# A change to a kernel

A Trainium2 kernel in Tile. Each change is traced through the code before it is run; then its result is given, and at the end why.

## The inputs

The reference program's inputs, by name, type and shape:

~~~text
L0_attn_x: float32 [4, 1024, 256]
L0_attn_Wqkvg: float32 [1024, 256]
L0_attn_bqkvg: float32 [1024]
L0_attn_wave_frequency: float32 [16]
L0_attn_wave_damping: float32 [16]
L0_attn_wave_phase: float32 [16]
L0_attn_field_coupling: float32 [16, 16]
L0_attn_Wout: float32 [256, 256]
L0_attn_bout: float32 [256]
L0_ffn_w_gate: float32 [704, 256]
L0_ffn_w_up: float32 [704, 256]
L0_ffn_w_down: float32 [256, 704]
L1_attn_w_qkv: float32 [256, 768]
L1_attn_w_out: float32 [256, 256]
L1_attn_b_out: float32 [256]
L1_ffn_Wr: float32 [256, 8]
L1_ffn_Wg: float32 [8, 256, 512]
L1_ffn_Wu: float32 [8, 256, 512]
L1_ffn_Wd: float32 [8, 512, 256]
L1_ffn_Sg: float32 [256, 512]
L1_ffn_Su: float32 [256, 512]
L1_ffn_Sd: float32 [512, 256]
~~~

## The kernel

This version passes the check below. Parts that the changes do not touch are left out, as marked.

~~~python
from contextlib import ExitStack
import concourse.bass as bass
import concourse.tile as tile
from concourse import mybir
from concourse.masks import make_identity
F32 = mybir.dt.float32
FR = mybir.dt.float32r
BF = mybir.dt.bfloat16
I32 = mybir.dt.int32
U32 = mybir.dt.uint32
AF = mybir.ActivationFunctionType
ALU = mybir.AluOpType
AX = mybir.AxisListType
PSUM = bass.MemoryType.PSUM
DRAM = bass.MemoryType.DRAM
P = 128
T = 4096
NB = 4
NS = 1024
D = 256
H = 16
HD = 16
G = 512
I = 704
NE = 8
ED = 512
TWO_PI = 6.283185307179586
PI = 3.141592653589793
def _split_2pi():
    import numpy as np
    c1 = np.float32(6.28125)
    c2 = np.float32(TWO_PI - 6.28125)
    c2 = np.frombuffer((np.frombuffer(c2.tobytes(), np.uint32) & np.uint32(0xFFFFF000)).tobytes(), np.float32)[0]
    c3 = np.float32(TWO_PI - float(c1) - float(c2))
    return float(c1), float(c2), float(c3)
class Net:
    def __init__(self, tc, ctx, a, out):
        self.tc, self.nc, self.a, self.out = tc, tc.nc, a, out
        self.ctx = ctx
        self.const = ctx.enter_context(tc.tile_pool(name="const", bufs=1))
        self.dram = ctx.enter_context(tc.tile_pool(name="dram", bufs=1, space=DRAM))
        self.ps = None
        self.n = 0
    def nm(self, s):
        self.n += 1
        return f"{s}_{self.n}"
    def mm(self, dt=F32):
        return self.ps.tile([P, 512], dt, tag="mm", name=self.nm("mm"))
    def mm3(self, out, wh, wl, xh, xl, first, last):
        nc = self.nc
        nc.tensor.matmul(out, wh, xh, start=first, stop=False)
        nc.tensor.matmul(out, wl, xh, start=False, stop=False)
        nc.tensor.matmul(out, wh, xl, start=False, stop=last)
    def split(self, hi, lo, src, he="act", le="dve"):
        nc = self.nc
        if he == "act":
            nc.scalar.activation(hi, src, AF.Copy)
        elif he == "dve":
            nc.vector.tensor_copy(hi, src)
        eng = nc.vector if le == "dve" else nc.gpsimd
        eng.tensor_tensor(lo, src, hi.bitcast(F32), ALU.subtract)
    def setup(self):
        nc = self.nc
        c = self.const
        self.ident = c.tile([P, P], F32, name="ident")
        make_identity(nc, self.ident)
        self.mhalf = c.tile([P, 8], F32, name="mhalf")
        nc.gpsimd.memset(self.mhalf, -0.5)
    def load_split(self, pool, ap, n, name, ring):
        nc = self.nc
        hi = pool.tile([P, 2, n], FR, name=name + "h")
        lo = pool.tile([P, 2, n], FR, name=name + "l")
        step = min(n, 512)
# ... lines 74 to 81 left out
    def layernorm(self, pool, xs, sums, n, dve=False):
        nc = self.nc
        t = lambda tag: pool.tile([P, n], F32, tag=tag, bufs=2, name=self.nm(tag))
        nm, ss, rs, nb = t("ln_nm"), t("ln_ss"), t("ln_rs"), t("ln_nb")
        nc.vector.tensor_scalar(nm, sums, -1.0 / D, None, ALU.mult)
        for j in range(n):
            jk = pool.tile([P, D], BF, tag="ln_jk", bufs=2, name=self.nm("ln_jk"))
            nc.scalar.activation(jk, xs[j], AF.Square, bias=nm[:, j : j + 1], accum_out=ss[:, j : j + 1])
        nc.vector.tensor_scalar(rs, ss, 1.0 / D, 1e-5, ALU.mult, ALU.add)
        if dve:
            rs = self.rsqrt(t, rs)
        else:
            nc.gpsimd.tensor_tensor(rs, rs, self.mhalf[:, :n], ALU.pow)
        nc.vector.tensor_tensor(nb, nm, rs, ALU.mult)
        for j in range(n):
            nc.scalar.activation(xs[j], xs[j], AF.Identity, bias=nb[:, j : j + 1], scale=rs[:, j : j + 1])
    def rsqrt(self, t, v):
        V = self.nc.vector
        y, h, q = t("rq_y"), t("rq_h"), t("rq_q")
        yi = y.bitcast(I32)
        V.tensor_scalar(yi, v.bitcast(I32), 1, None, ALU.logical_shift_right)
        V.tensor_scalar(yi, yi, -1.0, float(0x5F3759DF), ALU.mult, ALU.add)
        V.tensor_scalar(h, v, -0.5, None, ALU.mult)
        for _ in range(3):
            V.tensor_tensor(q, y, y, ALU.mult)
            V.tensor_tensor(q, q, h, ALU.mult)
            V.scalar_tensor_tensor(y, q, 1.5, y, ALU.add, ALU.mult)
        return y
    def resid(self, x, ps, sums, j, scale=1.0):
        self.nc.vector.scalar_tensor_tensor(x, ps, scale, x, ALU.mult, ALU.add, accum_out=sums[:, j : j + 1])
    def wave_tables(self, wp, wtp):
# ... lines 113 to 115 left out
        MAGIC = 1.5 * 2.0**23
        w = wtp
        if True:
            par = w.tile([P, 3], F32, name="par")
            nc.sync.dma_start(out=par, in_=a["wavepar"])
            ti = w.tile([P, 64], I32, name="ti")
            nc.gpsimd.iota(ti, pattern=[[1, 64]], base=0, channel_multiplier=64)
            nc.vector.tensor_scalar(ti, ti, 511, None, ALU.bitwise_and)
            tf = w.tile([P, 64], F32, name="tf")
            nc.vector.tensor_copy(tf, ti)
            om = par[:, 0:1]
            omh = w.tile([P, 1], F32, name="omh")
            oml = w.tile([P, 1], F32, name="oml")
            nc.vector.tensor_scalar(omh.bitcast(U32), om.bitcast(U32), 0xFFFFF000, None, ALU.bitwise_and)
            nc.vector.tensor_tensor(oml, om, omh, ALU.subtract)
            def t(name):
                return w.tile([P, 64], F32, name=name)
# ... lines 133 to 135 left out
            def rounded(dst, src):
                nc.vector.tensor_scalar(dst, src, 1.0 / TWO_PI, MAGIC, ALU.mult, ALU.add)
                nc.vector.tensor_scalar(dst, dst, MAGIC, None, ALU.subtract)
            def reduce2pi(dst, src):
                nc.vector.scalar_tensor_tensor(dst, n, -C1, src, ALU.mult, ALU.add)
                nc.vector.scalar_tensor_tensor(dst, n, -C2, dst, ALU.mult, ALU.add)
                nc.vector.scalar_tensor_tensor(dst, n, -C3, dst, ALU.mult, ALU.add)
# ... lines 143 to 156 left out
            scr = self.dram.tile([4, 16, 512], F32, name="tabs")
            for i, o in enumerate(outs):
                nc.sync.dma_start(out=scr[i].rearrange("h (j u) -> (h j) u", u=64), in_=o)
            for i, nm in enumerate(("cw", "sw", "cp", "sp")):
                for cc in range(2):
                    tb = wp.tile([P, 512], F32, name=f"tab_{nm}{cc}")
                    nc.sync.dma_start(out=tb, in_=scr[i, cc * 8 : cc * 8 + 8, None, :].broadcast_to([8, 16, 512]))
                    tabs[nm, cc] = tb
            ed = w.tile([P, 1], F32, name="ed")
            nc.scalar.activation(ed, par[:, 1:2], AF.Exp)
            nc.vector.tensor_scalar(ed, ed, 1.0, None, ALU.add)
            aq = w.tile([P, 1], F32, name="aq")
            nc.vector.reciprocal(aq, ed)
            lna = w.tile([P, 1], F32, name="lna")
# ... lines 171 to 175 left out
            sm = w.tile([P, 1], F32, name="sm")
            nc.vector.tensor_reduce(sm, ka, AX.X, ALU.add, apply_absolute_value=True)
            rsel = w.tile([P, 16], F32, name="rsel")
# ... lines 179 to 183 left out
            nrm = w.tile([16, 1], F32, name="nrm")
            nc.vector.tensor_scalar(nrm, pn[:16, :1], 1e-8, None, ALU.max)
            rn = w.tile([16, 1], F32, name="rn")
            nc.vector.reciprocal(rn, nrm)
            fc = w.tile([16, 16], F32, name="fc")
            nc.sync.dma_start(out=fc, in_=a["field_coupling"])
            mx = w.tile([16, 1], F32, name="mx")
            nc.vector.tensor_reduce(mx, fc, AX.X, ALU.max, negate=True)
            ef = w.tile([16, 16], F32, name="ef")
            es = w.tile([16, 1], F32, name="es")
            nc.scalar.activation(ef, fc, AF.Exp, bias=mx, accum_out=es)
            ei = w.tile([16, 1], F32, name="ei")
# ... lines 196 to 199 left out
            ct = w.tile([16, 16], F32, name="ct")
            nc.vector.tensor_scalar(ct, pt[:16, :16], rn, 0.5, ALU.mult, ALU.mult)
            esel = w.tile([16, 256], F32, name="esel")
# ... lines 203 to 205 left out
            dm = w.tile([P, 16], I32, name="dm")
            nc.gpsimd.iota(dm, pattern=[[-1, 16]], base=16, channel_multiplier=1)
            nc.vector.tensor_scalar(dm, dm, 15, None, ALU.bitwise_and)
            dmf = w.tile([P, 16], F32, name="dmf")
# ... lines 210 to 212 left out
            for kc in range(2):
                pm = self.mm()
                nc.tensor.matmul(pm[:, :16], esel[:, kc * P : (kc + 1) * P], ct, start=True, stop=True)
                m16 = w.tile([P, 16], F32, name=f"m16_{kc}")
                nc.vector.tensor_copy(m16, pm[:, :16])
                m = w.tile([P, 256], F32, name=f"m_{kc}")
# ... lines 219 to 224 left out
                mh = wp.tile([P, 256], FR, name=f"cmh{kc}")
                ml = wp.tile([P, 256], FR, name=f"cml{kc}")
# ... lines 227 to 229 left out
            dpar = w.tile([P, 2], F32, name="dpar")
            nc.sync.dma_start(out=dpar, in_=a["damp2"])
            self.av = wp.tile([P, 2], F32, name="av")
            e2 = w.tile([P, 2], F32, name="e2")
# ... lines 234 to 237 left out
    def attn0_setup(self, wp, wk):
        nc, a = self.nc, self.a
        self.bq = wp.tile([P, 8], F32, name="bq")
        nc.sync.dma_start(out=self.bq, in_=a["bq2"])
        self.wqh = wp.tile([P, 2, 1024], FR, name="wqh")
        self.wql = wp.tile([P, 2, 1024], FR, name="wql")
        self.woh = wp.tile([P, 2, 256], FR, name="woh")
        self.wol = wp.tile([P, 2, 256], FR, name="wol")
        self.bgh = wp.tile([P, 2], F32, name="bgh")
        nc.vector.tensor_scalar(self.bgh, self.bq[:, 6:8], 0.5, None, ALU.mult)
        self.bo = wp.tile([P, 256], F32, name="bo")
        wq = a["WqkvgT"].rearrange("(c p) m -> p c m", p=P)
        wo = a["WoutT"].rearrange("(c p) m -> p c m", p=P)
        def part(dh, dl, src):
            raw = wk.tile([P, 512], F32, tag="t", bufs=self.tb, name=self.nm("st"))
            v = raw.rearrange("p (c n) -> p c n", c=2)
            nc.sync.dma_start(out=v, in_=src)
            self.split(dh, dl, v)
        ps = [
            lambda cs=slice(m * 256, (m + 1) * 256): part(self.wqh[:, :, cs], self.wql[:, :, cs], wq[:, :, cs]) for m in (1, 2, 0, 3)
        ]
        def last():
            part(self.woh, self.wol, wo)
            nc.sync.dma_start(out=self.bo, in_=a["bout"].to_broadcast([P, 256]))
        return ps + [last]
    def attn0_load(self, b, blk, wk):
        nc, a = self.nc, self.a
        t0 = b * NS + blk * 512
        xh = wk.tile([P, 2, 512], FR, tag="xh", bufs=2, name=self.nm("xh"))
        xl = wk.tile([P, 2, 512], FR, tag="xl", bufs=2, name=self.nm("xl"))
        src = a["xT"][:, t0 : t0 + 512].rearrange("(c p) t -> p c t", p=P)
        for kc in range(2):
            xr = wk.tile([P, 512], F32, tag="t", bufs=self.tb, name=self.nm("xr"))
            nc.sync.dma_start(out=xr, in_=src[:, kc, :])
            self.split(xh[:, kc, :], xl[:, kc, :], xr, le="pool" if b or not blk else "dve")
        self.a0[b, blk] = (xh, xl)
    def attn0_units(self, b, wk, X):
        nc, a = self.nc, self.a
        tt = lambda n: wk.tile([P, 512], F32, tag="t", bufs=self.tb, name=self.nm(n))
# ... lines 277 to 279 left out
        def proj(m, blk):
            xh, xl = self.a0[b, blk]
            ps = self.mm()
            for kc in range(2):
                ms = slice(m * P, (m + 1) * P)
                self.mm3(ps, self.wqh[:, kc, ms], self.wql[:, kc, ms], xh[:, kc, :], xl[:, kc, :], kc == 0, kc == 1)
            return ps
        def elu1(m, blk):
            ps = proj(m, blk)
            e, r, f = tt("e"), tt("r"), tt("f")
            nc.scalar.activation(e, ps, AF.Exp, bias=self.bq[:, m : m + 1])
            nc.scalar.activation(r, ps, AF.Relu, bias=self.bq[:, m : m + 1])
            nc.vector.scalar_tensor_tensor(f, e, 1.0, r, ALU.min, ALU.add)
            return f
        def kv(c, blk):
# ... lines 295 to 298 left out
            if blk == 1:
                s = wk.tile([P, 1], F32, tag=f"sb{c}", name=self.nm("sb"))
# ... lines 301 to 319 left out
            ch = wk.tile([P, 512], FR, tag=f"ch{c}", bufs=1, name=self.nm("ch"))
            cl = wk.tile([P, 512], FR, tag=f"cl{c}", bufs=1, name=self.nm("cl"))
            self.split(ch, cl, cv)
            sb["h", c], sb["l", c] = ch, cl
        def gate(blk):
            for c in range(2):
                qf = elu1(c, blk)
                pg = proj(6 + c, blk)
                tg = tt("tg")
                nc.scalar.activation(tg, pg, AF.Tanh, bias=self.bgh[:, c : c + 1], scale=0.5)
                q = wk.tile([P, 512], F32, tag="qg", bufs=5, name=self.nm("qg"))
                nc.vector.scalar_tensor_tensor(q, tg, 1.0, qf, ALU.add, ALU.mult)
                qg[blk, c] = q
        def couple():
            for mc in range(2):
# ... lines 335 to 338 left out
                fc = wk.tile([P, 1], F32, tag=f"fc{mc}", name=self.nm("fc"))
# ... lines 340 to 343 left out
                new = lambda tag: wk.tile([P, 512], FR, tag=tag, bufs=self.ob, name=self.nm("oh"))
# ... lines 345 to 351 left out
        def load(half):
            t0 = b * NS + half * 512
            c0 = t0 // P
            ins = nc.sync.dma_start(out=X[:, c0 : c0 + 4, :], in_=a["xN"][t0 : t0 + 512, :].rearrange("(j p) d -> p j d", p=P))
            self.tc.keep_in_program_order(ins)
            x = X[:, c0 : c0 + 4, :]
            nc.gpsimd.tensor_tensor(x, x, self.bo[:, None, :].broadcast_to([P, 4, 256]), ALU.add)
        def outp(half):
            c0 = (b * NS + half * 512) // P
            res = []
            sums = wk.tile([P, 4], F32, tag="sums", bufs=2, name=self.nm("sums"))
# ... lines 363 to 384 left out
    def quant(self, pool, src, shape, tag, bufs=2, xn_eng="dve", out_eng="dve", m_eng="act"):
# ... lines 386 to 389 left out
        nb = n // 16
        v = lambda t: t.rearrange("p (b k) -> p b k", k=16)
        bc = lambda t: t[:, :, None].broadcast_to([P, nb, 16])
        am = pool.tile([P, nb], F32, tag="am" + tag, bufs=bufs, name=self.nm("am"))
        nc.vector.tensor_reduce(am, v(src), AX.X, ALU.max, apply_absolute_value=True)
        ns = pool.tile([P, nb], F32, tag="ns" + tag, bufs=bufs, name=self.nm("ns"))
        nc.vector.tensor_scalar(ns, am, -1.0 / 6.0, -1e-12, ALU.mult, ALU.min)
        r = pool.tile([P, nb], F32, tag="rr" + tag, bufs=bufs, name=self.nm("rr"))
        nc.vector.reciprocal(r, ns)
        mxn = 704 if tag == "h" else n
        xn = pool.tile([P, mxn], F32, tag="xn" + tag, bufs=bufs, name=self.nm("xn"))
# ... lines 401 to 404 left out
        else:
            r2 = pool.tile([P, nb], F32, tag="r2" + tag, bufs=bufs, name=self.nm("r2"))
            nc.gpsimd.tensor_scalar(r2, r, shrink, 1.0, ALU.mult, ALU.mult)
            nc.gpsimd.tensor_tensor(v(xn), v(src), bc(r2), ALU.mult)
        m = pool.tile([P, mxn], F32, tag="qm" + tag, bufs=bufs, name=self.nm("qm"))
# ... lines 410 to 423 left out
    def ffn_setup(self, wp, st):
        nc, a = self.nc, self.a
        self.c0n = self.const.tile([P, 1], F32, name="c0n")
        nc.gpsimd.memset(self.c0n, -1.5 * 2.0**22)
        self.wgh = wp.tile([P, 2, 2, 704], FR, name="wgh")
        self.wgl = wp.tile([P, 2, 2, 704], FR, name="wgl")
        self.wdh = wp.tile([P, 6, 256], FR, name="wdh")
        self.wdl = wp.tile([P, 6, 256], FR, name="wdl")
        nc.vector.memset(self.wdh[0:64, 5, :].bitcast(F32), 0.0)
        nc.vector.memset(self.wdl[0:64, 5, :].bitcast(F32), 0.0)
        def up(gi, nm, part):
            wt = st.tile([P, 704], F32, tag="h", bufs=2, name=self.nm("w"))
# ... lines 436 to 452 left out
        def down(rt):
            w = st.tile([P, 704], F32, tag="h", bufs=2, name=self.nm("wd"))
# ... lines 455 to 469 left out
    def ffn_units(self, blk, wk, X):
        nc = self.nc
        st = {}
        def f1(j):
            x = X[:, blk * 4 + j, :]
            xq = self.quant(wk, x, [256], "x", xn_eng="pool", out_eng="pool")
            pt = self.mm()
            for kc in range(2):
                nc.tensor.transpose(pt[:, kc * P : (kc + 1) * P], xq[:, kc * P : (kc + 1) * P], self.ident)
            xh = wk.tile([P, 256], FR, tag="fxh", name=self.nm("fxh"))
            xl = wk.tile([P, 256], FR, tag="fxl", name=self.nm("fxl"))
            self.split(xh, xl, pt[:, :256])
            st["x", j] = (xh, xl)
        def f2(j):
            xh, xl = st["x", j]
            h = wk.tile([P, 704], F32, tag="h", bufs=2, name=self.nm("h"))
            for hf in range(2):
                cs = slice(hf * 352, (hf + 1) * 352)
                gu = []
                for gi, tag in enumerate(("G", "U")):
                    pg = self.gu.tile([P, 512], F32, tag=tag, name=self.nm(tag))
# ... lines 491 to 501 left out
        def f3(j):
            st["h", j] = self.quant(wk, st["h", j], [704], "h", xn_eng=self.hxn, m_eng=self.hm)
        def f4(j):
            h = st["h", j]
            hh = wk.tile([P, 6, P], FR, tag="hh", name=self.nm("hh"))
            hl = wk.tile([P, 6, P], FR, tag="hl", name=self.nm("hl"))
# ... lines 508 to 521 left out
            if j == 0:
                st["s"] = wk.tile([P, 4], F32, tag="sums", bufs=2, name=self.nm("sums"))
# ... lines 524 to 527 left out
    def fuse(self, wp, st, name, lT, r, mcs):
        nc = self.nc
        hi = wp.tile([P, 2, 256], FR, name=name + "h")
        lo = wp.tile([P, 2, 256], FR, name=name + "l")
        for mc in range(2):
            ps = self.mm()
            for kc in range(2):
                nc.tensor.matmul(ps[:, :256], lT(kc, mc), r(kc), start=kc == 0, stop=kc == 1)
            self.split(hi[:, mc, :], lo[:, mc, :], ps[:, :256])
        return hi, lo
    def attn1_setup(self, wp):
        nc, a = self.nc, self.a
        with self.tc.tile_pool(name="l1st", bufs=1, side="right", reuse_waits="tile") as st:
            wq = st.tile([P, 4, 256], F32, name="l1wq")
            nc.sync.dma_start(out=wq, in_=a["wqkvT"][0:512, :].rearrange("(c p) i -> p c i", p=P))
            wo = st.tile([P, 2, 256], F32, name="l1wo")
            nc.sync.dma_start(out=wo, in_=a["wout1"].rearrange("(c p) i -> p c i", p=P))
            ms = lambda mc: slice(mc * P, (mc + 1) * P)
            self.Ah, self.Al = self.fuse(wp, st, "A", lambda kc, mc: wq[:, kc, ms(mc)], lambda kc: wq[:, 2 + kc, :], 2)
            self.Bh, self.Bl = self.fuse(wp, st, "B", lambda kc, mc: wq[:, 2 + kc, ms(mc)], lambda kc: wo[:, kc, :], 2)
            self.bo1 = wp.tile([P, 256], F32, name="bo1")
            nc.sync.dma_start(out=self.bo1, in_=a["bout1"].to_broadcast([P, 256]))
            mf = st.tile([P, 256], F32, name="maskf")
            nc.gpsimd.memset(mf, 0.0)
            nc.gpsimd.affine_select(out=mf, in_=mf, pattern=[[-1, 256]], compare_op=ALU.is_ge, fill=-3.0e38, base=128, channel_multiplier=1)
            self.mask = wp.tile([P, 256], FR, name="mask")
            nc.vector.tensor_copy(self.mask, mf)
            self.identr = wp.tile([P, P], FR, name="identr")
            nc.vector.tensor_copy(self.identr, self.ident)
    def attn1_units(self, b, q, wk, X):
        nc = self.nc
        st = self.a1
        c0 = b * 8 + q * 4
        def prep():
            xh = wk.tile([P, 2, 640], FR, tag="x2h", bufs=2, name=self.nm("x2h"))
            xl = wk.tile([P, 2, 640], FR, tag="x2l", bufs=2, name=self.nm("x2l"))
            if q == 0:
                nc.gpsimd.memset(xh[:, :, 0:P].bitcast(F32), 0.0)
                nc.gpsimd.memset(xl[:, :, 0:P].bitcast(F32), 0.0)
            else:
                nc.gpsimd.tensor_copy(xh[:, :, 0:P], st["xh"][:, :, 512:640].bitcast(F32))
                nc.gpsimd.tensor_copy(xl[:, :, 0:P], st["xl"][:, :, 512:640].bitcast(F32))
            st["xh"], st["xl"] = xh, xl
            for kc in range(2):
                pt = self.mm()
                for j in range(4):
                    nc.tensor.transpose(pt[:, j * P : (j + 1) * P], X[:, c0 + j, kc * P : (kc + 1) * P], self.ident)
                self.split(xh[:, kc, P:640], xl[:, kc, P:640], pt)
            xb = X[:, c0 : c0 + 4, :]
            nc.gpsimd.tensor_tensor(xb, xb, self.bo1[:, None, :].broadcast_to([P, 4, 256]), ALU.add)
            yh = wk.tile([P, 2, 512], FR, tag="yh", bufs=1, name=self.nm("yh"))
            yl = wk.tile([P, 2, 512], FR, tag="yl", bufs=1, name=self.nm("yl"))
            for mc in range(2):
                py = self.mm()
                ms = slice(mc * P, (mc + 1) * P)
                for kc in range(2):
                    self.mm3(py, self.Ah[:, kc, ms], self.Al[:, kc, ms], xh[:, kc, P:640], xl[:, kc, P:640], kc == 0, kc == 1)
                self.split(yh[:, mc, :], yl[:, mc, :], py)
            st["y"] = (yh, yl)
        def sim(j):
            w = q * 4 + j
            xh, xl = st["xh"], st["xl"]
            yh, yl = st["y"]
            tk = slice(P + j * P, P + (j + 1) * P)
            pz = self.mm()
            o = pz[:, :256]
            for kc in range(2):
                nc.tensor.matmul(o, xh[:, kc, tk], self.Bh[:, kc, :], start=kc == 0, stop=False)
                nc.tensor.matmul(o, xh[:, kc, tk], self.Bl[:, kc, :], start=False, stop=False)
                nc.tensor.matmul(o, xl[:, kc, tk], self.Bh[:, kc, :], start=False, stop=kc == 1)
            zh = wk.tile([P, 256], FR, tag="zh", bufs=3, name=self.nm("zh"))
            zl = wk.tile([P, 256], FR, tag="zl", bufs=3, name=self.nm("zl"))
            self.split(zh, zl, o)
            st["z", w] = (zh, zl)
            psim = self.mm()
            s = psim[:, :256]
            ks = slice(j * P, (j + 2) * P)
            js = slice(j * P, (j + 1) * P)
            nc.tensor.matmul(s, self.identr, self.mask, start=True, stop=False)
            for kc in range(2):
                self.mm3(s, yh[:, kc, js], yl[:, kc, js], xh[:, kc, ks], xl[:, kc, ks], False, kc == 1)
            mx = wk.tile([P, 1], F32, tag="mx", bufs=3, name=self.nm("mx"))
            nc.vector.tensor_reduce(mx, s, AX.X, ALU.max)
            nm = wk.tile([P, 1], F32, tag="nmx", bufs=3, name=self.nm("nmx"))
            nc.vector.tensor_scalar(nm, mx, -1.0 / 16.0, None, ALU.mult)
            pe = wk.tile([P, 256], F32, tag="pe", name=self.nm("pe"))
            sm = wk.tile([P, 1], F32, tag="sm", bufs=3, name=self.nm("sm"))
            nc.scalar.activation(pe, s, AF.Exp, bias=nm, scale=1.0 / 16.0, accum_out=sm)
            ri = wk.tile([P, 1], F32, tag="ri", bufs=3, name=self.nm("ri"))
            nc.vector.reciprocal(ri, sm)
            st["p", w] = (pe, ri)
        def pv(j):
            w = q * 4 + j
            pe, ri = st["p", w]
            ppt = self.mm()
            kcs = [1] if w == 0 else [0, 1]
            for kc in kcs:
                nc.tensor.transpose(ppt[:, kc * P : (kc + 1) * P], pe[:, kc * P : (kc + 1) * P], self.ident)
            k0 = kcs[0] * P
            ph = wk.tile([P, 256], FR, tag="ph", name=self.nm("ph"))
            pl = wk.tile([P, 256], FR, tag="pl", name=self.nm("pl"))
            self.split(ph[:, k0:], pl[:, k0:], ppt[:, k0:256])
            po = self.mm()
            o = po[:, :256]
            for kc in kcs:
                ks = slice(kc * P, (kc + 1) * P)
                z_h, z_l = st["z", w - 1 + kc]
                nc.tensor.matmul(o, ph[:, ks], z_h, start=kc == kcs[0], stop=False)
                nc.tensor.matmul(o, ph[:, ks], z_l, start=False, stop=False)
                nc.tensor.matmul(o, pl[:, ks], z_h, start=False, stop=kc == 1)
            x = X[:, c0 + j, :]
            if j == 0:
                st["s"] = wk.tile([P, 4], F32, tag="sums1", bufs=2, name=self.nm("sums1"))
            self.resid(x, o, st["s"], j, ri)
            if j == 3:
                self.layernorm(wk, [X[:, c0 + k, :] for k in range(4)], st["s"], 4)
                nc.sync.dma_start(
                    out=self.x3d[c0 * P : (c0 + 4) * P, :].rearrange("(j p) d -> p j d", p=P), in_=X[:, c0 : c0 + 4, :]
                )
        return [
            [prep, lambda: sim(0)],
            [lambda: sim(1), lambda: pv(0)],
            [lambda: sim(2), lambda: pv(1)],
            [lambda: sim(3), lambda: pv(2), lambda: pv(3)],
        ]
    def moe_scratch(self):
        self.x3d = self.dram.tile([T, D], F32, name="x3d")
    def split_weights(self, wp, raw, tag):
        def part(i):
            cs = slice(i * 1024, (i + 1) * 1024)
            eh = wp.tile([P, 1024], FR, tag=f"{tag}h{i}", name=self.nm("eh"))
            el = wp.tile([P, 1024], FR, tag=f"{tag}l{i}", name=self.nm("el"))
            self.split(eh, el, raw[:, cs], le=self.wle[i])
            return eh, el
        return [lambda i=i: part(i) for i in range(3)]
    def load_weights(self, raw, g, u, d):
        for i, w in enumerate((g, u, d)):
            self.nc.sync.dma_start(
                out=raw[:, i * 1024 : (i + 1) * 1024].rearrange("p (c n) -> p c n", c=2 if i < 2 else 4),
                in_=w.rearrange("(c p) n -> p c n", p=P),
            )
    def shared_weights(self, wp, st):
        raw = st.tile([P, 3072], F32, name="shraw")
        self.load_weights(raw, self.a["Sg"], self.a["Su"], self.a["Sd"])
        self.sw = [u() for u in self.split_weights(wp, raw, "sw")]
    def router_setup(self, wp, st):
        nc, a = self.nc, self.a
        wr = st.tile([P, 2, 8], F32, name="wr")
        nc.sync.dma_start(out=wr, in_=a["Wr"].rearrange("(c p) e -> p c e", p=P))
        self.wrh = wp.tile([P, 2, 8], FR, name="wrh")
        self.wrl = wp.tile([P, 2, 8], FR, name="wrl")
        self.split(self.wrh, self.wrl, wr)
    def xt(self, wk, src):
        nc = self.nc
        xh = wk.tile([P, 2, 256], FR, tag="rxh", name=self.nm("rxh"))
        xl = wk.tile([P, 2, 256], FR, tag="rxl", name=self.nm("rxl"))
        pt = self.mm()
        for kc in range(2):
            for s in range(2):
                o = (kc * 2 + s) * P
                nc.tensor.transpose(pt[:, o : o + P], src(s)[:, kc * P : (kc + 1) * P], self.ident)
        v = pt.rearrange("p (c n) -> p c n", c=2)
        self.split(xh, xl, v)
        return xh, xl
    def router(self, xh, xl, L, tile):
        nc = self.nc
        pr = self.mm()
        for s in range(2):
            o = pr[:, s * 8 : (s + 1) * 8]
            ts = slice(s * P, (s + 1) * P)
            for kc in range(2):
                self.mm3(o, xh[:, kc, ts], xl[:, kc, ts], self.wrh[:, kc, :], self.wrl[:, kc, :], kc == 0, kc == 1)
        nc.vector.tensor_copy(L[:, tile * 2 : tile * 2 + 2, :], pr[:, :16].rearrange("p (c e) -> p c e", e=8))
    def expert(self, wk, w, x, emit):
        nc = self.nc
        st = {}
        def up(mp):
            xh, xl = x()
            if mp == 0:
                st["hh"] = wk.tile([P, 4, 256], FR, tag="rhh", name=self.nm("rhh"))
                st["hl"] = wk.tile([P, 4, 256], FR, tag="rhl", name=self.nm("rhl"))
            pg, pu = self.mm(), self.mm()
            for wi, ps in enumerate((pg, pu)):
                eh, el = w()[wi]
                for i in range(2):
                    m = mp * 2 + i
                    o = ps[:, i * 256 : (i + 1) * 256]
                    for kc in range(2):
                        ws = slice(kc * 512 + m * P, kc * 512 + (m + 1) * P)
                        self.mm3(o, eh[:, ws], el[:, ws], xh[:, kc, :], xl[:, kc, :], kc == 0, kc == 1)
            sg = wk.tile([P, 512], F32, tag="rsg", name=self.nm("sg"))
            nc.scalar.activation(sg, pg, AF.Silu)
            nc.vector.tensor_tensor(sg, sg, pu, ALU.mult)
            v = sg.rearrange("p (c n) -> p c n", c=2)
            self.split(st["hh"][:, mp * 2 : mp * 2 + 2, :], st["hl"][:, mp * 2 : mp * 2 + 2, :], v)
        def down():
            eh, el = w()[2]
            hh, hl = st["hh"], st["hl"]
            po = self.mm()
            for s in range(2):
                js = slice(s * P, (s + 1) * P)
                o = po[:, s * 256 : (s + 1) * 256]
                for k in range(4):
                    ws = slice(k * 256, (k + 1) * 256)
                    self.mm3(o, hh[:, k, js], hl[:, k, js], eh[:, ws], el[:, ws], k == 0, k == 3)
            emit(po.rearrange("p (s d) -> p s d", s=2))
        return [lambda: up(0), lambda: up(1), down]
    def shared_units(self, wk, X, tile, L=None):
        st = {}
        c0 = tile * 2
        def first():
            st["x"] = self.xt(wk, lambda s: X[:, c0 + s, :])
            if L is not None:
                self.router(*st["x"], L, tile)
        def emit(o):
            x = X[:, c0 : c0 + 2, :]
            self.nc.vector.tensor_tensor(x, o, x, ALU.add)
        return [[], [first]] + self.expert(wk, lambda: self.sw, lambda: st["x"], emit)
    def flat(self, us, full):
        return us[1] + (us[2:] if full else [])
    def pipeline(self, seq, ld):
        n = len(seq)
        def load(i):
            if i < n:
                for u in seq[i][0]:
                    u()
        def prep(i):
            if i >= n:
                return []
            p = seq[i][1]
            return p() if callable(p) else p
        for i in range(ld):
            load(i)
        for u in prep(0):
            u()
        for i in range(-1, n):
            load(i + 1 + ld)
            ps = prep(i + 2)
            for u in ps[:2]:
                u()
            if i + 1 < n:
                seq[i + 1][2]()
            for u in ps[2:3]:
                u()
            if i >= 0:
                seq[i][4]()
            if i + 1 < n:
                seq[i + 1][3]()
            for u in ps[3:]:
                u()
    def routing(self, rp, L, S):
        nc, tc = self.nc, self.tc
        V = nc.vector
# ... lines 781 to 785 left out
        def t(shape, dt=F32):
            n[0] += 1
            return rp.tile(shape, dt, name=f"rt{n[0]}")
# ... lines 789 to 818 left out
        mx = t([P, 32])
# ... lines 820 to 823 left out
        sm = t([P, 32])
# ... lines 825 to 844 left out
        self.wt = self.const.tile([P, 2, 32], F32, name="wt12")
        for k in range(2):
            V.tensor_tensor(self.wt[:, k, :], m[k], dn, ALU.mult)
        O = t([P, 8, 32])
# ... lines 849 to 859 left out
        MG = 1.5 * 2.0**23
# ... lines 861 to 878 left out
        self.eid = self.const.tile([1, ntl], I32, name="eid")
        V.tensor_copy(self.eid, ef)
        self.six = self.const.tile([P, 2, 32], I32, name="six")
        pm = self.mm()
        po = pm[:, : 2 * nq].rearrange("p (f q) -> p f q", f=2)
        for k in range(2):
# ... lines 885 to 894 left out
            CH = 4
            for c0 in range(0, 32, CH):
                cs = slice(c0, c0 + CH)
                J = rp.tile([P, CH, P], BF, tag="J", bufs=2, name=self.nm("J"))
                R = rp.tile([P, CH, 2, nq], BF, tag="R", bufs=2, name=self.nm("R"))
# ... lines 900 to 912 left out
        self.gix = self.const.tile([P, nq], I32, name="gix")
        V.tensor_copy(self.gix, fa)
        self.Ys = self.dram.tile([ntl * S, D], F32, name="Ys")
    def routed_units(self, wk, ew, gk, i):
        nc, a = self.nc, self.a
        st = {}
        def load():
            v = nc.sync.value_load(self.eid[0:1, i : i + 1], min_val=0, max_val=NE - 1)
            raw = ew.tile([P, 3072], F32, tag="raw", name=self.nm("raw"))
            self.load_weights(raw, *(a[n][bass.ds(v, 1)].rearrange("o k n -> (o k) n") for n in ("Wg", "Wu", "Wd")))
            st["raw"] = raw
            g = gk.tile([P, 2, 256], F32, tag="rg", bufs=3, name=self.nm("rg"))
            for s in range(2):
                q = i * 2 + s
                nc.gpsimd.indirect_dma_start(
                    out=g[:, s, :], out_offset=None, in_=self.x3d, in_offset=bass.IndirectOffsetOnAxis(ap=self.gix[:, q : q + 1], axis=0)
                )
            st["g"] = g
        def prep():
            ps = self.split_weights(ew, st["raw"], "e")
            st["w"] = []
            def x():
                st["x"] = self.xt(wk, lambda s: st["g"][:, s, :])
            return [x] + [lambda i=i: st["w"].append(ps[i]()) for i in range(3)]
        def emit(o):
            y = gk.tile([P, 2, 256], F32, tag="ry", bufs=3, name=self.nm("ry"))
            nc.scalar.activation(y, o, AF.Copy)
            nc.sync.dma_start(out=self.Ys[i * 256 : (i + 1) * 256, :].rearrange("(s p) d -> p s d", p=P), in_=y)
        return [[load], prep] + self.expert(wk, lambda: st["w"], lambda: st["x"], emit)
    def combine_units(self, gk, X, blk):
        nc = self.nc
        ys = {}
        def gather():
            for j in range(4):
                for k in range(2):
                    c = blk * 4 + j
                    y = gk.tile([P, 256], F32, tag="cy", bufs=self.cyb, name=self.nm("cy"))
                    nc.gpsimd.indirect_dma_start(
                        out=y, out_offset=None, in_=self.Ys, in_offset=bass.IndirectOffsetOnAxis(ap=self.six[:, k, c : c + 1], axis=0)
                    )
                    ys[j, k] = y
        def fin():
            res = []
            sums = gk.tile([P, 4], F32, tag="csums", bufs=2, name=self.nm("csums"))
            for j in range(4):
                c = blk * 4 + j
                x = X[:, c, :]
                nc.vector.scalar_tensor_tensor(x, ys[j, 0], self.wt[:, 0, c : c + 1], x, ALU.mult, ALU.add)
                self.resid(x, ys[j, 1], sums, j, self.wt[:, 1, c : c + 1])
                res.append(x)
            self.layernorm(gk, res, sums, 4, True)
            nc.sync.dma_start(
                out=self.out[blk * 512 : (blk + 1) * 512, :].rearrange("(j p) d -> p j d", p=P), in_=X[:, blk * 4 : blk * 4 + 4, :]
            )
        return gather, fin
def net_kernel(tc, a, out, nb=2, pre=2, lagf=10, laga=0, lags=5, tb=9, ob=2, cyb=16, ldist=2, hxn="pool", hm="act", sxn="dve", sout="pool", wle=("dve", "dve", "dve")):
    S = 256
    with ExitStack() as ctx:
        net = Net(tc, ctx, a, out)
        net.hxn, net.hm, net.sxn, net.sout, net.wle = hxn, hm, sxn, sout, wle
        net.tb, net.ob, net.cyb = tb, ob, cyb
        net.setup()
        net.moe_scratch()
        net.a1, net.a0 = {}, {}
        pool = lambda st, name, bufs=1, **k: st.enter_context(tc.tile_pool(name=name, bufs=bufs, reuse_waits="tile", **k))
        X = net.const.tile([P, 32, 256], F32, name="X")
        L = net.const.tile([P, 32, 8], F32, name="L")
        with ExitStack() as ab:
            net.ps = pool(ab, "psA", 6, space=PSUM)
            net.gu = pool(ab, "gu", 1, space=PSUM)
            ph = ExitStack()
            aw = pool(ph, "aw", 1, side="right")
            ak = pool(ph, "ak", 2, side="right")
# ... lines 986 to 1002 left out
            def ffn(t):
                for d in (3, 2, 1, 0):
                    i = t - lagf - d
                    if 0 <= i < 32:
                        fu[i][d]()
            for t in range(2, 32):
# ... lines 1009 to 1011 left out
                if 3 <= t < 3 + len(fs):
                    fs[t - 3]()
            ph.close()
            sw = pool(ctx, "sw", 1, side="right")
            sk = pool(ctx, "sk", 2, side="right")
            with ExitStack() as ph:
                bw = pool(ph, "bw", 1, side="right")
                net.attn1_setup(bw)
                with tc.tile_pool(name="shst", bufs=1, side="right", reuse_waits="tile") as shst:
                    net.router_setup(bw, shst)
                    net.shared_weights(sw, shst)
                bk = pool(ph, "bk", 2, side="right")
                n1 = [u for b in range(NB) for q in range(2) for u in net.attn1_units(b, q, bk, X)]
                for t in range(32, 32 + 40):
                    ffn(t)
                    i = t - 32 - laga
                    if 0 <= i < 32:
                        for u in n1[i]:
                            u()
                    i = t - 32 - laga - lags
                    if 0 <= i < 32 and i % 2 == 0:
                        for u in net.flat(net.shared_units(sk, X, i // 2, L), i // 4 < nb):
                            u()
            ph.close()
        with ExitStack() as ph:
            net.ps = pool(ph, "psC", 8, space=PSUM)
            ew = pool(ph, "ew", 2)
            gk = pool(ph, "gk", 2)
            with tc.tile_pool(name="rp", bufs=1, side="right", reuse_waits="tile") as rp:
                net.routing(rp, L, S)
            n = net.ntl
            sh = lambda tile: net.shared_units(sk, X, tile)
            seq = [sh(tile) for tile in range(2 * nb, 2 * (nb + pre))]
            seq += [net.routed_units(sk, ew, gk, i) for i in range(n)]
            done = {len(seq) - 1: "gather"}
            cu = [net.combine_units(gk, X, blk) for blk in range(8)]
            for tile in range(2 * (nb + pre), 16):
                seq.append(sh(tile))
            net.pipeline(seq, ldist)
            for blk in range(8):
                cu[blk][0]()
                cu[blk][1]()
_IN_ORDER = [
# ... lines 1055 to 1088 left out
def kernel(**inputs):
# ... lines 1090 to 1094 left out
    for name in _IN_ORDER:
        arr = lay[name]
        arrays[f"in_{name}_dram"] = arr
        a[name] = nc.dram_tensor(f"in_{name}_dram", arr.shape, mybir.dt.from_np(arr.dtype), kind="ExternalInput").ap()
    out = nc.dram_tensor("out_0_dram", (T, D), F32, kind="ExternalOutput").ap()
# ... lines 1100 to 1104 left out
~~~

## The check

Each version is built for the chip and then run in the instruction-level simulator with its race detector on. The run must end, and the outputs must be finite and agree with the reference within bounds. A version can fail by a data race, a semaphore race, a deadlock, NaN or inf, wrong values, a read of memory that it has not written, or a refusal by the build. The simulator fills memory that was never written with NaN and refuses most reads of bytes that still belong to an earlier tile. Tile gives a tile its slot at its first write; tiles of one tag take their slots in the order in which the code first writes them, while other ready work may be reordered; a deadlock over slots is found when the kernel is built. The race detector takes semaphore waits and drains, with what follows from them, as order. Queue order serves between TensorE's matmuls and transposes, except in the row-tile case below; on another engine it does not order a compute instruction's write after an earlier compute instruction's read, whatever the distance. It also counts as data races, when nothing orders them, two engines on one PSUM bank and 32-partition quadrant, reads included; two matmuls from different row tiles of one tiling mode into one bank and quadrant; and two Pool instructions in which different Q7 cores both read or both write the same 16 partitions, the cores being counted from each operand's start partition. A wait on an engine's compute instruction covers its earlier compute instructions. Most reads of SBUF or PSUM bytes last written under another tensor's name are refused, padding included.

## Change 1, to the kernel above

~~~diff
--- before.py
+++ after.py
@@ -554,20 +554,21 @@
             nc.vector.tensor_copy(self.mask, mf)
             self.identr = wp.tile([P, P], FR, name="identr")
             nc.vector.tensor_copy(self.identr, self.ident)
-    def attn1_units(self, b, q, wk, X):
-        nc = self.nc
-        st = self.a1
-        c0 = b * 8 + q * 4
-        def prep():
+    def attn1_steps(self, g0, g1, wk, X):
+        nc = self.nc
+        st = {}
+        nb = self.ab
+        def prep(g):
+            c0 = g * 4
             xh = wk.tile([P, 2, 640], FR, tag="x2h", bufs=2, name=self.nm("x2h"))
             xl = wk.tile([P, 2, 640], FR, tag="x2l", bufs=2, name=self.nm("x2l"))
-            if q == 0:
+            if g % 2 == 0:
                 nc.gpsimd.memset(xh[:, :, 0:P].bitcast(F32), 0.0)
                 nc.gpsimd.memset(xl[:, :, 0:P].bitcast(F32), 0.0)
             else:
-                nc.gpsimd.tensor_copy(xh[:, :, 0:P], st["xh"][:, :, 512:640].bitcast(F32))
-                nc.gpsimd.tensor_copy(xl[:, :, 0:P], st["xl"][:, :, 512:640].bitcast(F32))
-            st["xh"], st["xl"] = xh, xl
+                ph, pl, _, _ = st["x", g - 1]
+                nc.gpsimd.tensor_copy(xh[:, :, 0:P], ph[:, :, 512:640].bitcast(F32))
+                nc.gpsimd.tensor_copy(xl[:, :, 0:P], pl[:, :, 512:640].bitcast(F32))
             for kc in range(2):
                 pt = self.mm()
                 for j in range(4):
@@ -575,28 +576,25 @@
                 self.split(xh[:, kc, P:640], xl[:, kc, P:640], pt)
             xb = X[:, c0 : c0 + 4, :]
             nc.gpsimd.tensor_tensor(xb, xb, self.bo1[:, None, :].broadcast_to([P, 4, 256]), ALU.add)
-            yh = wk.tile([P, 2, 512], FR, tag="yh", bufs=1, name=self.nm("yh"))
-            yl = wk.tile([P, 2, 512], FR, tag="yl", bufs=1, name=self.nm("yl"))
+            yh = wk.tile([P, 2, 512], FR, tag="yh", bufs=self.yb, name=self.nm("yh"))
+            yl = wk.tile([P, 2, 512], FR, tag="yl", bufs=self.yb, name=self.nm("yl"))
             for mc in range(2):
                 py = self.mm()
                 ms = slice(mc * P, (mc + 1) * P)
                 for kc in range(2):
                     self.mm3(py, self.Ah[:, kc, ms], self.Al[:, kc, ms], xh[:, kc, P:640], xl[:, kc, P:640], kc == 0, kc == 1)
                 self.split(yh[:, mc, :], yl[:, mc, :], py)
-            st["y"] = (yh, yl)
-        def sim(j):
-            w = q * 4 + j
-            xh, xl = st["xh"], st["xl"]
-            yh, yl = st["y"]
+            st["x", g] = (xh, xl, yh, yl)
+        def sim(w):
+            j = w % 4
+            xh, xl, yh, yl = st["x", w // 4]
             tk = slice(P + j * P, P + (j + 1) * P)
             pz = self.mm()
             o = pz[:, :256]
             for kc in range(2):
-                nc.tensor.matmul(o, xh[:, kc, tk], self.Bh[:, kc, :], start=kc == 0, stop=False)
-                nc.tensor.matmul(o, xh[:, kc, tk], self.Bl[:, kc, :], start=False, stop=False)
-                nc.tensor.matmul(o, xl[:, kc, tk], self.Bh[:, kc, :], start=False, stop=kc == 1)
-            zh = wk.tile([P, 256], FR, tag="zh", bufs=3, name=self.nm("zh"))
-            zl = wk.tile([P, 256], FR, tag="zl", bufs=3, name=self.nm("zl"))
+                self.mm3(o, xh[:, kc, tk], xl[:, kc, tk], self.Bh[:, kc, :], self.Bl[:, kc, :], kc == 0, kc == 1)
+            zh = wk.tile([P, 256], FR, tag="zh", bufs=nb + 2, name=self.nm("zh"))
+            zl = wk.tile([P, 256], FR, tag="zl", bufs=nb + 2, name=self.nm("zl"))
             self.split(zh, zl, o)
             st["z", w] = (zh, zl)
             psim = self.mm()
@@ -606,21 +604,21 @@
             nc.tensor.matmul(s, self.identr, self.mask, start=True, stop=False)
             for kc in range(2):
                 self.mm3(s, yh[:, kc, js], yl[:, kc, js], xh[:, kc, ks], xl[:, kc, ks], False, kc == 1)
-            mx = wk.tile([P, 1], F32, tag="mx", bufs=3, name=self.nm("mx"))
+            mx = wk.tile([P, 1], F32, tag="mx", bufs=nb, name=self.nm("mx"))
             nc.vector.tensor_reduce(mx, s, AX.X, ALU.max)
-            nm = wk.tile([P, 1], F32, tag="nmx", bufs=3, name=self.nm("nmx"))
+            nm = wk.tile([P, 1], F32, tag="nmx", bufs=nb, name=self.nm("nmx"))
             nc.vector.tensor_scalar(nm, mx, -1.0 / 16.0, None, ALU.mult)
-            pe = wk.tile([P, 256], F32, tag="pe", name=self.nm("pe"))
-            sm = wk.tile([P, 1], F32, tag="sm", bufs=3, name=self.nm("sm"))
+            pe = wk.tile([P, 256], F32, tag="pe", bufs=nb, name=self.nm("pe"))
+            sm = wk.tile([P, 1], F32, tag="sm", bufs=nb, name=self.nm("sm"))
             nc.scalar.activation(pe, s, AF.Exp, bias=nm, scale=1.0 / 16.0, accum_out=sm)
-            ri = wk.tile([P, 1], F32, tag="ri", bufs=3, name=self.nm("ri"))
+            ri = wk.tile([P, 1], F32, tag="ri", bufs=nb, name=self.nm("ri"))
             nc.vector.reciprocal(ri, sm)
             st["p", w] = (pe, ri)
-        def pv(j):
-            w = q * 4 + j
+        def pv(w):
+            g, j = w // 4, w % 4
             pe, ri = st["p", w]
             ppt = self.mm()
-            kcs = [1] if w == 0 else [0, 1]
+            kcs = [1] if w % 8 == 0 else [0, 1]
             for kc in kcs:
                 nc.tensor.transpose(ppt[:, kc * P : (kc + 1) * P], pe[:, kc * P : (kc + 1) * P], self.ident)
             k0 = kcs[0] * P
@@ -632,24 +630,32 @@
             for kc in kcs:
                 ks = slice(kc * P, (kc + 1) * P)
                 z_h, z_l = st["z", w - 1 + kc]
-                nc.tensor.matmul(o, ph[:, ks], z_h, start=kc == kcs[0], stop=False)
-                nc.tensor.matmul(o, ph[:, ks], z_l, start=False, stop=False)
-                nc.tensor.matmul(o, pl[:, ks], z_h, start=False, stop=kc == 1)
-            x = X[:, c0 + j, :]
+                self.mm3(o, ph[:, ks], pl[:, ks], z_h, z_l, kc == kcs[0], kc == 1)
+            x = X[:, w, :]
             if j == 0:
                 st["s"] = wk.tile([P, 4], F32, tag="sums1", bufs=2, name=self.nm("sums1"))
             self.resid(x, o, st["s"], j, ri)
             if j == 3:
-                self.layernorm(wk, [X[:, c0 + k, :] for k in range(4)], st["s"], 4)
+                c0 = g * 4
+                self.layernorm(wk, [X[:, c0 + k, :] for k in range(4)], st["s"], 4, self.l1)
                 nc.sync.dma_start(
                     out=self.x3d[c0 * P : (c0 + 4) * P, :].rearrange("(j p) d -> p j d", p=P), in_=X[:, c0 : c0 + 4, :]
                 )
-        return [
-            [prep, lambda: sim(0)],
-            [lambda: sim(1), lambda: pv(0)],
-            [lambda: sim(2), lambda: pv(1)],
-            [lambda: sim(3), lambda: pv(2), lambda: pv(3)],
-        ]
+        def step(s):
+            us = []
+            if s < 0:
+                return [lambda: prep(g0)]
+            g = g0 + (s + self.pl) // 4
+            if (s + self.pl) % 4 == 0 and g0 < g < g1:
+                us.append(lambda: prep(g))
+            w = g0 * 4 + s
+            if w < g1 * 4:
+                us.append(lambda: sim(w))
+            v = w - self.vl
+            if g0 * 4 <= v < g1 * 4:
+                us.append(lambda: pv(v))
+            return us
+        return [step(s) for s in range(-1, (g1 - g0) * 4 + self.vl)]
     def moe_scratch(self):
         self.x3d = self.dram.tile([T, D], F32, name="x3d")
     def split_weights(self, wp, raw, tag):
@@ -674,9 +680,10 @@
         nc, a = self.nc, self.a
         wr = st.tile([P, 2, 8], F32, name="wr")
         nc.sync.dma_start(out=wr, in_=a["Wr"].rearrange("(c p) e -> p c e", p=P))
-        self.wrh = wp.tile([P, 2, 8], FR, name="wrh")
-        self.wrl = wp.tile([P, 2, 8], FR, name="wrl")
-        self.split(self.wrh, self.wrl, wr)
+        self.wr = wp.tile([P, 2, 16], FR, name="wr16")
+        self.split(self.wr[:, :, 0:8], self.wr[:, :, 8:16], wr)
+        self.wsel = wp.tile([16, 8], F32, name="wsel")
+        nc.vector.tensor_tensor(self.wsel, self.ident[0:16, 0:8], self.ident[0:16, 8:16], ALU.add)
     def xt(self, wk, src):
         nc = self.nc
         xh = wk.tile([P, 2, 256], FR, tag="rxh", name=self.nm("rxh"))
@@ -689,15 +696,18 @@
         v = pt.rearrange("p (c n) -> p c n", c=2)
         self.split(xh, xl, v)
         return xh, xl
-    def router(self, xh, xl, L, tile):
+    def router(self, wk, xh, xl, L, tile):
         nc = self.nc
         pr = self.mm()
+        for kc in range(2):
+            nc.tensor.matmul(pr[:16, :256], self.wr[:, kc, :], xh[:, kc, :], start=kc == 0, stop=False)
+            nc.tensor.matmul(pr[:16, :256], self.wr[:, kc, :], xl[:, kc, :], start=False, stop=kc == 1)
+        lg = wk.tile([16, 256], F32, tag="lg", bufs=1, name=self.nm("lg"))
+        nc.vector.tensor_copy(lg, pr[:16, :256])
+        pt = self.mm()
         for s in range(2):
-            o = pr[:, s * 8 : (s + 1) * 8]
-            ts = slice(s * P, (s + 1) * P)
-            for kc in range(2):
-                self.mm3(o, xh[:, kc, ts], xl[:, kc, ts], self.wrh[:, kc, :], self.wrl[:, kc, :], kc == 0, kc == 1)
-        nc.vector.tensor_copy(L[:, tile * 2 : tile * 2 + 2, :], pr[:, :16].rearrange("p (c e) -> p c e", e=8))
+            nc.tensor.matmul(pt[:, s * 8 : (s + 1) * 8], lg[:, s * P : (s + 1) * P], self.wsel, start=True, stop=True)
+        nc.vector.tensor_copy(L[:, tile * 2 : tile * 2 + 2, :], pt[:, :16].rearrange("p (c e) -> p c e", e=8))
     def expert(self, wk, w, x, emit):
         nc = self.nc
         st = {}
@@ -738,7 +748,7 @@
         def first():
             st["x"] = self.xt(wk, lambda s: X[:, c0 + s, :])
             if L is not None:
-                self.router(*st["x"], L, tile)
+                self.router(wk, *st["x"], L, tile)
         def emit(o):
             x = X[:, c0 : c0 + 2, :]
             self.nc.vector.tensor_tensor(x, o, x, ALU.add)
@@ -965,18 +975,19 @@
                 out=self.out[blk * 512 : (blk + 1) * 512, :].rearrange("(j p) d -> p j d", p=P), in_=X[:, blk * 4 : blk * 4 + 4, :]
             )
         return gather, fin
-def net_kernel(tc, a, out, nb=2, pre=2, lagf=10, laga=0, lags=5, tb=9, ob=2, cyb=16, ldist=2, hxn="pool", hm="act", sxn="dve", sout="pool", wle=("dve", "dve", "dve")):
+def net_kernel(tc, a, out, nb1=2, nb2=4, pre=2, hold=0, fi=4, b1p=(1, 3, 1, 1), b2p=(2, 4, 2, 2), l1=False, lagf=10, laga=0, lags=6, tb=9, ob=2, cyb=16, ldist=2, hxn="pool", hm="act", sxn="dve", sout="pool", wle=("dve", "dve", "dve")):
     S = 256
     with ExitStack() as ctx:
         net = Net(tc, ctx, a, out)
         net.hxn, net.hm, net.sxn, net.sout, net.wle = hxn, hm, sxn, sout, wle
-        net.tb, net.ob, net.cyb = tb, ob, cyb
+        net.tb, net.ob, net.cyb, net.l1 = tb, ob, cyb, l1
         net.setup()
         net.moe_scratch()
         net.a1, net.a0 = {}, {}
         pool = lambda st, name, bufs=1, **k: st.enter_context(tc.tile_pool(name=name, bufs=bufs, reuse_waits="tile", **k))
         X = net.const.tile([P, 32, 256], F32, name="X")
         L = net.const.tile([P, 32, 8], F32, name="L")
+        b2 = ExitStack()
         with ExitStack() as ab:
             net.ps = pool(ab, "psA", 6, space=PSUM)
             net.gu = pool(ab, "gu", 1, space=PSUM)
@@ -1014,25 +1025,44 @@
             ph.close()
             sw = pool(ctx, "sw", 1, side="right")
             sk = pool(ctx, "sk", 2, side="right")
+            bw = pool(b2, "bw", 1, side="right")
+            net.attn1_setup(bw)
+            with tc.tile_pool(name="shst", bufs=1, side="right", reuse_waits="tile") as shst:
+                net.router_setup(bw, shst)
+                net.shared_weights(sw, shst)
+            net.yb, net.ab, net.vl, net.pl = b1p
             with ExitStack() as ph:
-                bw = pool(ph, "bw", 1, side="right")
-                net.attn1_setup(bw)
-                with tc.tile_pool(name="shst", bufs=1, side="right", reuse_waits="tile") as shst:
-                    net.router_setup(bw, shst)
-                    net.shared_weights(sw, shst)
-                bk = pool(ph, "bk", 2, side="right")
-                n1 = [u for b in range(NB) for q in range(2) for u in net.attn1_units(b, q, bk, X)]
-                for t in range(32, 32 + 40):
+                bk = pool(ph, "bk1", 2, side="right")
+                n1 = net.attn1_steps(0, 4, bk, X)
+                for t in range(32, 32 + max(35 + lagf - 32, laga + len(n1), laga + lags + 16)):
                     ffn(t)
                     i = t - 32 - laga
-                    if 0 <= i < 32:
+                    if 0 <= i < len(n1):
                         for u in n1[i]:
                             u()
-                    i = t - 32 - laga - lags
-                    if 0 <= i < 32 and i % 2 == 0:
-                        for u in net.flat(net.shared_units(sk, X, i // 2, L), i // 4 < nb):
+                    i -= lags
+                    if 0 <= i and i % 2 == 0 and i // 2 < 8 - hold:
+                        for u in net.flat(net.shared_units(sk, X, i // 2, L), i // 2 < nb1):
                             u()
-            ph.close()
+        with b2:
+            net.ps = pool(b2, "psB", 8, space=PSUM)
+            net.yb, net.ab, net.vl, net.pl = b2p
+            bk = pool(b2, "bk2", 2, side="right")
+            n1 = net.attn1_steps(4, 8, bk, X)
+            nxt = 8 - hold
+            free = list(range(nb1, nb1 + nb2))
+            for i in range(32):
+                if i < len(n1):
+                    for u in n1[i]:
+                        u()
+                if i % 2 == 0 and nxt < 16 and (nxt < 8 or i >= (nxt - 8) * 2 + lags):
+                    for u in net.flat(net.shared_units(sk, X, nxt, L), False):
+                        u()
+                    nxt += 1
+                if i % fi == fi - 1 and free and free[0] < nxt:
+                    for u in net.flat(net.shared_units(sk, X, free.pop(0)), True):
+                        u()
+            assert nxt == 16 and not free
         with ExitStack() as ph:
             net.ps = pool(ph, "psC", 8, space=PSUM)
             ew = pool(ph, "ew", 2)
@@ -1041,11 +1071,11 @@
                 net.routing(rp, L, S)
             n = net.ntl
             sh = lambda tile: net.shared_units(sk, X, tile)
-            seq = [sh(tile) for tile in range(2 * nb, 2 * (nb + pre))]
+            seq = [sh(tile) for tile in range(nb1 + nb2, nb1 + nb2 + pre)]
             seq += [net.routed_units(sk, ew, gk, i) for i in range(n)]
             done = {len(seq) - 1: "gather"}
             cu = [net.combine_units(gk, X, blk) for blk in range(8)]
-            for tile in range(2 * (nb + pre), 16):
+            for tile in range(nb1 + nb2 + pre, 16):
                 seq.append(sh(tile))
             net.pipeline(seq, ldist)
             for blk in range(8):
~~~

### Trace

1. Hunks in order.
- `attn1_units` becomes `attn1_steps(g0, g1)`: local `st`, global window index `w`, groups `g`; tags `yh/yl` bufs `yb`, `zh/zl` bufs `ab+2`, `mx/nmx/pe/sm/ri` bufs `ab`; two matmul triples become `mm3`; `step(s)` schedules prep, sim, pv.
- `router_setup`: one FR tile `wr16` [P,2,16] holding hi and lo; new F32 `wsel` [16,8].
- `router`: PSUM `pr[:16,:256]`, SBUF tag `lg` in `sk`, second PSUM tile `pt`, copy to `L`.
- `net_kernel`: `bw` moves to stack `b2`; groups 0–3 in `bk1` under psA and gu; groups 4–7 in `bk2` under psB (8 bufs); shared tiles redistributed.

2. Step schedule, phase 1 (yb=1, ab=3, vl=1, pl=1). `n1` has 18 entries, and `n1[i]` is `step(i-1)`. prep(0) at i=0; prep(g) at s=4g−1; sim(w) at s=w; pv(v) at s=v+1. The lambdas capture `g`, `w`, `v` local to each `step` call, so the binding is per step. pv(3), with layernorm of group 0, stands at s=4, i=5; pv(15) at s=16, i=17.

3. Do routers read X after layernorm and after the `x3d` store? After `i -= lags` (6), tile k runs at original i=6+2k. Tiles 0,1 (i=6,8) need i=5; tiles 2,3 (i=10,12) need pv(7) at i=9; tiles 6,7 (i=18,20) need i=17. All come later. The loop length is max(13,18,22)=22, so i=0..21 covers tile 7.

4. FFN order. `ffn(t)` runs `fu[i][d]` with i=t−10−d; the last is i=31, d=3 at t=44, inside t≤53. prep(0) at t=32 and prep(1) at t=36 match the old times. prep(3) at t=44 needs chunks 12–15, whose f4 ends at t=28. No ffn work remains for phase 2, where `gu` is closed.

5. Phase 2 (yb=2, ab=4, vl=2, pl=2). 19 entries. prep(5) at s=2, prep(6) at s=6, prep(7) at s=10; pv(19) at s=5 (i=6), pv(23) i=10, pv(27) i=14, pv(31) i=18. Router for `nxt` needs i ≥ (nxt−8)·2+6: tile 8 at i=6, written after `n1[6]` in the same trip; 9 at 8; 10 at 10; 12 at 14; 14 at 18; 15 at 20. Each follows its layernorm. `free`=[2,3,4,5] pops at i=3,7,11,15, and the assert holds. Full shared passes: 0,1, then 2–5, then 6,7, then 8–15: each tile once, each after its router read. Group 4 is even, so it memsets and never asks for `st["x",3]`; `w % 8 == 0` skips z[w−1] at w=16, 24.

6. prep(g) takes the slot of group g−2, whose readers after prep(g−2) itself (sims of g−2, and for odd g−1 the copy in prep(g−1)) are all written earlier: in phase 2 prep(6) at s=6 against sim(19) at s=3. No inversion. For `zh`: phase 1 has 5 slots; phase 2 has 6, and z[w−6] is last read by pv(w−5), earlier. `pe` with 4 slots and lag 2 has 3 live tiles. `yh` in phase 2: prep(5) takes the second slot, prep(6) at s=6 waits only on sims up to s=3.

7. Slot order of `yh/yl` in phase 1, `bufs=self.yb` = 1. At s=3: `g = g0 + (3+1)//4` = 1, the condition holds, and `us` = [prep(1), sim(3), pv(2)]. So prep(1) is written before sim(3). prep(1) first writes the new `yh` in `self.split(yh[:, mc, :], yl[:, mc, :], py)`, while sim(3) reads `st["x", 0]`, the old `yh`, in `self.mm3(s, yh[:, kc, js], ...)`. The single slot is released only after sim(3). In the old code prep came after sim(3) and pv(3). Does the inversion close a cycle, or can the scheduler run sim(3) first?

8. What sim(3) needs. Its PSUM tiles come from `self.mm()`, tag "mm", the same tag as prep's. Code order at s=3: pt, pt, py0, py1 (prep), pz, psim (sim), ppt, po (pv(2)). Tiles of a tag are first written in code order, so psim follows py0 and py1. The first writes of py0 and py1 are matmuls needing only `xh/xl` of group 1 and a free bank. They then hold two banks until the `yh` slot frees. psA has 6 bufs, leaving 4 for pz and psim. If a tile takes any free slot, pz is written, split into `zh` (slot free), psim runs, and `yh` is released. Even under strict rotation, pz and psim are the fifth and sixth allocations from the first pt, so they reuse slots of tiles written before prep(1): at t=36 the ffn tiles f4/f1 and earlier. These release independently of `yh`. The psim→`pe` write needs the slot of pe[0] (bufs 3), freed by pv(0). No cycle through "mm".

9. Engine queues. The ScalarE copy into the new `yh` stands in code before the ScalarE copy into `zh` and the Exp of sim(3). Tile gives the slot at first write and reorders other ready work, so the blocked copy is deferred. The old `yh` readers in sim(3) are TensorE matmuls only, depending on psim's slot, `identr`, `mask` and group-0 tiles; psim follows pz's first write, a matmul on the old `xh`, still live in the other `x2h` slot. Even with the ScalarE copy placed early, those matmuls need nothing from ScalarE after it, given the slots of step 8. The same pattern recurs at s=7 and s=11; router tiles come after in the trip. The inversion resolves.

10. Router operands. lhsT `self.wr[:, kc, :]` is [128,16] FR, rhs [128,256] FR, out 16 partitions × 256: rows 0–7 hi·x, rows 8–15 lo·x. Both halves are written by the split under the name `wr16`. `wsel[r,c] = ident[r,c]+ident[r,8+c]` adds rows c and c+8; both inputs start at partition 0. The second matmul is F32×F32 with K=16, out [128,8]; two `start=True` groups in one bank accumulate nothing, and both use row tile 0. Only `pt[:, :16]` and `pr[:16,:256]` are read, both written. The Trainium skill ("PSUM — Partial Sum Buffer") notes float32r matmuls force the column group mask yet clear by written quadrants; whether M=16 is accepted for float32r, the Trainium skill does not say.

11. `mm3` swaps only the order of terms two and three; the sums are the same set.

12. Space. PSUM: `ab` closes psA and gu before psB takes 8 banks; `b2` closes before psC. Right-side pools nest sw, sk, bw, bk1/bk2 and close in reverse. In `bk1`, per partition: zh/zl +4 KiB, pe +1 KiB; `sk` gains `lg` 1 KiB, about 6 KiB while the ffn pools are open. Those pool lines are left out, so the total cannot be formed. `bk2` adds about 17 KiB over the old `bk`, after `ab` closes.

13. Weighing. No fault is certain. The riskiest place is the single-slot `yh` rewritten ahead of sim(3); it is closed by `pool(ab, "psA", 6, ...)`, which leaves banks for pz and psim. Remaining risks, in order: SBUF space, the M=16 float32r matmul, a slot deadlock. The forecast is a pass.

Verdict before the run: it passes the check (chance of passing: 62 in 100).

### Result

The version passed the check.

## Why change 1 passed

A near version read memory that it had not written, or went out of bounds:

~~~text
RuntimeError: Attempt to read data for sbuf tensor L_69 (id: 9) accessed memory that's partially uninitialized
~~~

From that version to this one:

~~~diff
--- before.py
+++ after.py
@@ -1035,5 +1035,5 @@
                 bk = pool(ph, "bk1", 2, side="right")
                 n1 = net.attn1_steps(0, 4, bk, X)
-                for t in range(32, 32 + max(35 + lagf - 32, laga + len(n1))):
+                for t in range(32, 32 + max(35 + lagf - 32, laga + len(n1), laga + lags + 16)):
                     ffn(t)
                     i = t - 32 - laga
~~~

The rule comes from the code: every router tile 0–15 must write its slice of `L` before `net.routing(rp, L, S)`. The only printed writer is `nc.vector.tensor_copy(L[:, tile * 2 : tile * 2 + 2, :], ...)` in `router`.

The change splits these calls over two loops. The second starts at `nxt = 8 - hold` = 8, so the first must reach tiles 0–7. After `i -= lags` (6), tile k runs on trip 6+2k, so tile 7 runs on trip 20. The term `laga + lags + 16` makes the count max(13, 18, 22) = 22, trips 0–21, which covers it.

The near version has max(13, 18) = 18, trips 0–17. The last router call is tile 5 on trip 16. Tiles 6 and 7 (trips 18 and 20) are skipped, and `L[:, 12:16, :]` is never written. `assert nxt == 16 and not free` does not see this, as it counts only the second loop. The message names `L_69` as partially uninitialized. The reader is likely in `routing`, whose lines reading `L` are left out.

The original kernel was protected by `range(32, 32 + 40)`, which reached all 16 tiles. The pass holds for the simulator; the chip was not run.

The trace in hindsight. Step 3 decided it: "max(13,18,22)=22, so i=0..21 covers tile 7", with step 5 covering tiles 8–15. Step 13 ranked the single-slot `yh` as riskiest and did not list the loop bound.

Step 12 is false in "`bk2` adds about 17 KiB": yh/yl add 8, zh/zl 6 and `pe` 2, so 16 KiB; `lg` sits in `sk`. Step 8's "needing only `xh/xl` of group 1 and a free bank" omits `self.Ah`, also read.

The result settles SBUF space, the build's acceptance of the 16-column float32r matmul, and the absence of a slot deadlock. Steps 4, 8 and 12 rested partly on left-out ffn lines.

To carry over. When a lagged software pipeline is split into two loops, count the last trip that each lagged stage needs (here lag + 2·tile) against the loop bound. Check that the first loop's last index meets the second loop's first index, for every slice of the tile they fill.
